# A change to a kernel

A Trainium2 kernel in Tile for eight cores. Each change is traced through the code before it is run; then its result is given, and at the end why.

## The inputs

From the reference program:

~~~python
kernel_name = 'mk_seq_preln_d1_jaxref_r8_923712'
_drawn_inputs = setup_float32
def setup_float32(seed: int=0):
    np.random.seed(seed)
    _w = jnp.asarray
    def _L0_attn_setup():
        import jax, jax.numpy as jnp
        import numpy as np
        D_MODEL = 128
        D_STATE = 16
        D_CONV = 4
        EXPAND = 2
        D_INNER = EXPAND * D_MODEL
        DT_RANK = (D_MODEL + 15) // 16
        BATCH = 2
        SEQLEN = 256
        key = jax.random.key(0)
        ks = jax.random.split(key, 8)
        s = lambda k, shape, scale: jax.random.normal(k, shape, dtype=jnp.float32) * scale
        return {'x': s(ks[0], (BATCH, SEQLEN, D_MODEL), 1.0), 'W_in': s(ks[1], (D_MODEL, 2 * D_INNER), D_MODEL ** (-0.5)), 'conv_w': s(ks[2], (D_INNER, 1, D_CONV), 0.3), 'conv_b': jnp.zeros((D_INNER,), dtype=jnp.float32), 'W_x': s(ks[3], (D_INNER, DT_RANK + 2 * D_STATE), D_INNER ** (-0.5)), 'W_dt': s(ks[4], (DT_RANK, D_INNER), 2.0 * DT_RANK ** (-0.5)), 'b_dt': s(ks[5], (D_INNER,), 0.1), 'A_log': jnp.log(jnp.tile(jnp.arange(1, D_STATE + 1, dtype=jnp.float32), (D_INNER, 1))), 'D': jnp.ones((D_INNER,), dtype=jnp.float32), 'W_out': s(ks[6], (D_INNER, D_MODEL), D_INNER ** (-0.5))}
    _L0_attn_in = _L0_attn_setup()
    def _L0_ffn_setup():
        import jax, jax.numpy as jnp
        import numpy as np
        B, T, C = (4, 256, 128)
        E, FF, TOPK = (8, 256, 2)
        key = jax.random.key(0)
        k1, k2, k3, k4 = jax.random.split(key, 4)
        s_in = 1.0 / np.sqrt(C)
        s_ff = 1.0 / np.sqrt(FF)
        return {'x': jax.random.normal(k1, (B, T, C), dtype=jnp.float32), 'gate_w': jax.random.normal(k2, (E, C), dtype=jnp.float32) * s_in, 'w1': jax.random.normal(k3, (E, FF, C), dtype=jnp.float32) * s_in, 'w2': jax.random.normal(k4, (E, C, FF), dtype=jnp.float32) * s_ff}
    _L0_ffn_in = _L0_ffn_setup()
    _d = {'L0_attn_x': _L0_attn_in['x'], 'L0_attn_W_in': _L0_attn_in['W_in'], 'L0_attn_conv_w': _L0_attn_in['conv_w'], 'L0_attn_conv_b': _L0_attn_in['conv_b'], 'L0_attn_W_x': _L0_attn_in['W_x'], 'L0_attn_W_dt': _L0_attn_in['W_dt'], 'L0_attn_b_dt': _L0_attn_in['b_dt'], 'L0_attn_A_log': _L0_attn_in['A_log'], 'L0_attn_D': _L0_attn_in['D'], 'L0_attn_W_out': _L0_attn_in['W_out'], 'L0_ffn_gate_w': _L0_ffn_in['gate_w'], 'L0_ffn_w1': _L0_ffn_in['w1'], 'L0_ffn_w2': _L0_ffn_in['w2']}
    _x0 = _d['L0_attn_x']
    _d['L0_attn_x'] = jax.random.normal(jax.random.fold_in(jax.random.key(0), 1), (32, 256, 128), dtype=_x0.dtype)
    del _x0
    return _d
def setup_float32(seed=0):
    import zlib
    import numpy as np
    out = dict(_drawn_inputs(seed))
    spreads = {'L0_attn_conv_b': (0.0, 0.1), 'L0_attn_D': (1.0, 0.2)}
    factors = {'L0_attn_b_dt': 3.332}
    for name, (base, spread) in spreads.items():
        noise = np.random.default_rng([zlib.crc32(name.encode()), seed]).standard_normal(out[name].shape)
        drawn = base * np.exp(spread * noise) if base else spread * noise
        out[name] = jnp.asarray(drawn.astype(out[name].dtype))
    for name, factor in factors.items():
        out[name] = (out[name] * factor).astype(out[name].dtype)
    return out
def setup_inputs():
    return {k: jnp.asarray(v).astype(jnp.bfloat16) for k, v in setup_float32(0).items()}
~~~

## The kernel

This version passes the check below.

~~~python
import concourse.bass as bass
import concourse.tile as tile
from concourse import mybir
from contextlib import ExitStack
F32 = mybir.dt.float32
BF = mybir.dt.bfloat16
AF = mybir.ActivationFunctionType
ALU = mybir.AluOpType
ET = mybir.EngineType
PSUM = bass.MemoryType.PSUM
NE = 8
NS = 16
UNITS = [(0, 1), (1, 2), (3, 1)]
def tok(ap, j):
    base = (j // 2) * 256
    return ap[:, base + j % 2:base + 256:2]
def input_shard_spec():
    return {"L0_attn_x": (("core_a", "core_b", "hbm"), None, None)}
def kernel(tc, ins, outs):
    nc = tc.nc
    out = outs[0]
    x_d = ins["L0_attn_x"]
    groups = [list(range(8))]
    nu = len(UNITS)
    with ExitStack() as es:
        cp = es.enter_context(tc.sbuf_pool(name="const", bufs=1))
        hp = es.enter_context(tc.sbuf_pool(name="head", bufs=2))
        wp = es.enter_context(tc.sbuf_pool(name="work", bufs=2))
        dp = es.enter_context(tc.tile_pool(name="dscr", bufs=1, space=bass.MemoryType.DRAM))
        pb = es.enter_context(tc.tile_pool(name="pb", bufs=3, space=PSUM))
        py = es.enter_context(tc.tile_pool(name="py", bufs=2, space=PSUM))
        pm = es.enter_context(tc.tile_pool(name="pm", bufs=3, space=PSUM))
        x_sb = {}
        for u, (s0, ns) in enumerate(UNITS):
            x_sb[u] = cp.tile([128, 2 * ns, 128], BF, name=f"x{u}")
        def load_x(u, eng):
            s0, ns = UNITS[u]
            eng.dma_start(out=x_sb[u][:].rearrange("p (s j) c -> p s (j c)", j=2),
                          in_=x_d[s0:s0 + ns, :, :].rearrange("s (p j) c -> p s (j c)", j=2))
        load_x(0, nc.sync)
        cw1 = cp.tile([1, 1024], BF, name="cw1")
        nc.scalar.dma_start(out=cw1[:], in_=ins["L0_attn_conv_w"][:, :, :].rearrange("d o k -> o (d k)"))
        w_in = cp.tile([128, 512], BF, name="w_in")
        nc.sync.dma_start(out=w_in[:], in_=ins["L0_attn_W_in"][:, :])
        a_log = cp.tile([128, 2, NS], BF, name="a_log")
        nc.scalar.dma_start(out=a_log[:], in_=ins["L0_attn_A_log"][:, :].rearrange("(j p) n -> p j n", p=128))
        smb = cp.tile([6, 128], BF, name="smb")
        for i, k in enumerate(["L0_attn_conv_b", "L0_attn_b_dt", "L0_attn_D"]):
            nc.sync.dma_start(out=smb[2 * i:2 * i + 2, :], in_=ins[k][:].rearrange("(j p) -> j p", p=128))
        load_x(1, nc.sync)
        w_x = cp.tile([128, 2, 40], BF, name="w_x")
        nc.sync.dma_start(out=w_x[:], in_=ins["L0_attn_W_x"][:, :].rearrange("(j p) n -> p j n", p=128))
        w_dt = cp.tile([8, 256], BF, name="w_dt")
        nc.sync.dma_start(out=w_dt[:], in_=ins["L0_attn_W_dt"][:, :])
        load_x(2, nc.sync)
        w_out = cp.tile([128, 2, 128], BF, name="w_out")
        gw = cp.tile([8, 128], BF, name="gw")
        w1 = cp.tile([128, NE, 2, 128], BF, name="w1")
        w2 = cp.tile([128, NE, 256], BF, name="w2")
        ones = cp.tile([128, 128], BF, name="ones")
        nc.vector.memset(ones[:], 1.0)
        ident = cp.tile([128, 128], BF, name="ident")
        nc.gpsimd.affine_select(out=ident[:], in_=ones[:], pattern=[[1, 128]], compare_op=ALU.is_equal,
                                fill=0.0, base=0, channel_multiplier=-1)
        mhalf = cp.tile([128, 4], F32, name="mhalf")
        nc.vector.memset(mhalf[:], -0.5)
        eps = cp.tile([128, 1], F32, name="eps")
        nc.vector.memset(eps[:], 1e-5)
        sm = cp.tile([128, 3, 2], F32, name="sm")
        negA = cp.tile([128, 2, NS], F32, name="negA")
        expA = cp.tile([128, 2, NS], F32, name="expA")
        wk = [cp.tile([128, 4, 128], BF, name=f"wk{i}") for i in range(2)]
        dD = cp.tile([128, 2, 128], BF, name="dD")
        gT = cp.tile([128, 8], BF, name="gT")
        w1T = cp.tile([128, NE, 256], BF, name="w1T")
        w2T = cp.tile([128, NE, 2, 128], BF, name="w2T")
        def warm(n, w=128):
            ps = pm.tile([128, 128], F32, name="ps_w", tag="mm")
            for i in range(n):
                nc.tensor.matmul(ps[:, 0:w], lhsT=ones[:], rhs=ones[:, 0:w], start=True, stop=True)
        S = {}
        for u, (s0, ns) in enumerate(UNITS):
            S[u] = dict(ntt=2 * ns, T=256 * ns, ns=ns, s0=s0, G=2 // ns)
        clk = {"A": 0.0, "V": 0.0, "P": 0.0, "T": 0.0}
        def E(e, dur, dep=0.0):
            clk[e] = max(clk[e], dep) + dur
            return clk[e] + 0.1
        def vec(n, fast=False):
            return 0.068 + n * (0.00052 if fast else 0.00104)
        def act(n, ptr=False):
            return (0.145 if ptr else 0.055) + n * 0.00083
        def pe(n):
            return n * 0.0005
        def copy(out_, in_, n, dep):
            if clk["A"] + act(n) < clk["V"] + vec(n):
                nc.scalar.copy(out_, in_)
                return E("A", act(n), dep)
            nc.vector.tensor_copy(out_, in_)
            return E("V", vec(n), dep)
        def ln_stats(u, src, tag, on_act, dep):
            ntt = S[u]["ntt"]
            st = wp.tile([128, ntt, 6], F32, name="st", tag="st" + tag)
            mv = wp.tile([128, ntt, 2], F32, name="mv", tag="mv" + tag)
            for j in range(ntt):
                nc.vector.bn_stats(out=st[:, j, :], in_=src[:, j, :])
            for j in range(ntt):
                nc.vector.bn_aggr(out=mv[:, j, :], in_=st[:, j, :])
            t = E("V", 0.28 * ntt + 0.1, dep)
            rs = wp.tile([128, ntt], F32, name="rstd", tag="rstd" + tag)
            if on_act:
                nc.scalar.activation(out=rs[:], in_=mv[:, :, 1], func=AF.Ln, bias=eps[:])
                nc.scalar.activation(out=rs[:], in_=rs[:], func=AF.Exp, scale=-0.5)
            else:
                nc.vector.tensor_scalar(out=rs[:], in0=mv[:, :, 1], scalar1=1e-5, scalar2=None, op0=ALU.add)
                nc.gpsimd.tensor_tensor(out=rs[:], in0=rs[:], in1=mhalf[:, 0:ntt], op=ALU.pow)
                t = E("P", 1.0, E("V", 0.07))
            return mv, rs, t
        def ln_apply(u, src, dst, mv, rs, dep):
            ntt = S[u]["ntt"]
            for j in range(ntt):
                nc.vector.tensor_scalar(out=dst[:, j, :], in0=src[:, j, :], scalar1=mv[:, j, 0:1],
                                        scalar2=rs[:, j:j + 1], op0=ALU.subtract, op1=ALU.mult)
            return E("V", 0.22 * ntt, dep)
        def head_a(u):
            d = S[u]
            ntt, ns = d["ntt"], d["ns"]
            mv, rs, t = ln_stats(u, x_sb[u], "a", u == 0, 0.0)
            yield t
            xln = hp.tile([128, ntt, 128], BF, name="xln", tag="xln", bufs=2)
            t = ln_apply(u, x_sb[u], xln, mv, rs, t)
            yield t
            xT = hp.tile([128, ns, 260], BF, name=f"xT{u}", bufs=1)
            nc.gpsimd.memset(xT[:, :, 0:4], 0.0)
            ps = pm.tile([128, ns, 256], BF, name="ps_t", tag="mm")
            for j in range(ntt):
                nc.tensor.transpose(ps[:, j // 2, (j % 2) * 128:(j % 2) * 128 + 128], xln[:, j, :], ident[:])
            t = E("T", pe(128 * ntt), t)
            yield t
            nc.vector.tensor_copy(xT[:, :, 4:260].rearrange("p s (q j) -> p s j q", j=2), ps[:].rearrange("p s (j q) -> p s j q", j=2))
            d["xT"] = xT
            yield E("V", vec(256 * ns), t)
        def head_u(u):
            d = S[u]
            ntt, T, ns, xT = d["ntt"], d["T"], d["ns"], d["xT"]
            uu = d["u"] = hp.tile([128, 2, T], BF, name=f"uu{u}", bufs=1)
            for dt in range(2):
                ps = pm.tile([128, T], F32, name="ps_c", tag="mm")
                for k in range(4):
                    nc.tensor.matmul(ps[:].rearrange("p (s t) -> p s t", s=ns), lhsT=wk[dt][:, k, :],
                                     rhs=xT[:, :, 1 + k:257 + k], start=(k == 0), stop=(k == 3))
                t = E("T", pe(4 * T))
                nc.scalar.activation(out=uu[:, dt, :], in_=ps[:], func=AF.Silu, bias=sm[:, 0, dt:dt + 1])
                t = E("A", act(T, True), t)
                yield t
        def head_r(u):
            d = S[u]
            T, ns = d["T"], d["ns"]
            d["rs"] = hp.tile([128, 2, T], BF, name=f"rs{u}", bufs=1)
            for dt in range(2):
                ps = pm.tile([128, T], F32, name="ps_r", tag="mm")
                nc.tensor.matmul(ps[:].rearrange("p (s t) -> p s t", s=ns), lhsT=w_in[:, 256 + dt * 128:384 + dt * 128],
                                 rhs=d["xT"][:, :, 4:260], start=True, stop=True)
                nc.scalar.activation(out=d["rs"][:, dt, :], in_=ps[:], func=AF.Silu)
                t = E("A", act(T), E("T", pe(T)))
                yield 0.0
        def head_x(u):
            d = S[u]
            ntt, T, uu = d["ntt"], d["T"], d["u"]
            ps = pm.tile([40, T], F32, name="ps_x", tag="mm")
            for dt in range(2):
                nc.tensor.matmul(ps[:], lhsT=w_x[:, dt, :], rhs=uu[:, dt, :], start=(dt == 0), stop=(dt == 1))
            psb = pm.tile([128, ntt, NS], F32, name="ps_B", tag="mm")
            for j in range(ntt):
                for dt in range(2):
                    nc.tensor.matmul(psb[:, j, :], lhsT=tok(uu[:, dt, :], j), rhs=w_x[:, dt, 8:24],
                                     start=(dt == 0), stop=(dt == 1))
            t = E("T", pe(2 * T) + 0.08 * ntt)
            yield t
            dbc = d["dbc"] = hp.tile([40, T], BF, name=f"dbc{u}", bufs=1)
            nc.vector.tensor_copy(dbc[:], ps[:])
            bt = d["bt"] = hp.tile([128, ntt, NS], BF, name=f"bt{u}", bufs=1)
            nc.vector.tensor_copy(bt[:], psb[:])
            t = E("V", vec(T) + 0.12, t)
            scr = dp.tile([NS, T], BF, name=f"scr{u}")
            nc.sync.dma_start(out=scr[:], in_=dbc[24:40, :])
            crep = d["crep"] = hp.tile([128, NS, T], BF, name=f"crep{u}", bufs=1)
            for q in range(4):
                nc.sync.dma_start(out=crep[:, 4 * q:4 * q + 4, :], in_=scr[4 * q:4 * q + 4, :].partition_broadcast(128))
            d["diag"] = hp.tile([128, ntt, NS, 128], BF, name=f"diag{u}", bufs=1)
            if u > 0:
                pool_q.append((u, diag_all(u, 4)))
            yield t
        def head_d(u):
            d = S[u]
            T, dbc = d["T"], d["dbc"]
            dl = d["dl_"] = hp.tile([128, 2, T], BF, name=f"dl{u}", bufs=1)
            for dt in range(2):
                ps = pm.tile([128, T], F32, name="ps_d", tag="mm")
                nc.tensor.matmul(ps[:], lhsT=w_dt[:, dt * 128:(dt + 1) * 128], rhs=dbc[0:8, :], start=True, stop=True)
                nc.scalar.activation(out=dl[:, dt, :], in_=ps[:], func=AF.Softplus, bias=sm[:, 1, dt:dt + 1])
                t = E("A", act(T, True), E("T", pe(T)))
                yield t
        def head_e(u):
            d = S[u]
            ntt, T, ns, dl = d["ntt"], d["T"], d["ns"], d["dl_"]
            du = hp.tile([128, 2, T], BF, name="du", tag="du", bufs=1)
            duT = d["duT"] = hp.tile([128, ntt, 256], BF, name=f"duT{u}", bufs=1)
            pst = pm.tile([128, ntt, 256], BF, name="ps_t2", tag="mm")
            for dt in range(2):
                nc.vector.tensor_tensor(out=du[:, dt, :], in0=dl[:, dt, :], in1=d["u"][:, dt, :], op=ALU.mult)
                for j in range(ntt):
                    nc.tensor.transpose(pst[:, j, dt * 128:(dt + 1) * 128], tok(du[:, dt, :], j), ident[:])
            for s in range(ns):
                nc.vector.memset(dl[:, :, s * 256:s * 256 + 1], 1e30)
            d["dl"] = dl
            t = E("V", 2 * vec(T, True) + 0.05)
            d["t_dl"] = t
            t = E("T", pe(T * 2), t)
            yield t
            t = copy(duT[:], pst[:], 2 * T, t)
            d["t_duT"] = t
            d["yg"] = hp.tile([128, 2, T], BF, name="yg")
            d["ready"] = True
            yield t
        def diag(u, n0, n1):
            d = S[u]
            for j in range(d["ntt"]):
                nc.gpsimd.affine_select(out=d["diag"][:, j, n0:n1, :], in_=d["bt"][:, j, n0:n1, None].to_broadcast([128, n1 - n0, 128]),
                                        pattern=[[0, n1 - n0], [1, 128]], compare_op=ALU.is_equal, fill=0.0, base=0,
                                        channel_multiplier=-1)
                d["t_diag"] = E("P", 0.1 + 0.122 * (n1 - n0))
                if j == d["ntt"] - 1:
                    d["ndiag"] = n1
                yield 0.0
        def diag_all(u, step):
            for n0 in range(0, NS, step):
                yield from diag(u, n0, n0 + step)
        STEPS = []
        for u in range(nu):
            for dt in range(2):
                for n in range(0, NS, S[u]["G"]):
                    STEPS.append((u, dt, n))
        NSTEP = len(STEPS)
        at_, bt_, ht_, yt = {}, {}, {}, {}
        hct = []
        ygq = []
        eptr = [0]
        def emit_exp():
            k = eptr[0]
            u, dt, n = STEPS[k]
            d = S[u]
            T, G = d["T"], d["G"]
            a = wp.tile([128, G, T], F32, name="a", tag="a", bufs=16)
            for i in range(G):
                nc.scalar.activation(out=a[:, i, :], in_=d["dl"][:, dt, :], func=AF.Exp, scale=negA[:, dt, n + i:n + i + 1])
            at_[k] = (a, E("A", G * (0.188 + 0.00083 * T), d["t_dl"]))
            eptr[0] += 1
        def emit_b(g):
            u, dt, n = STEPS[g]
            d = S[u]
            T, G = d["T"], d["G"]
            b = pb.tile([128, 512], F32, name="b", tag="b")
            for i in range(G):
                for j in range(d["ntt"]):
                    nc.tensor.matmul(tok(b[:, i * T:(i + 1) * T], j), lhsT=d["duT"][:, j, dt * 128:(dt + 1) * 128],
                                     rhs=d["diag"][:, j, n + i, :], start=True, stop=True)
            bt_[g] = (b, E("T", 0.25, max(d["t_duT"], d["t_diag"] if d["ndiag"] <= n + G else 0.0)))
        def emit_scan(g):
            h = wp.tile([128, 512], BF, name="h", tag="h", bufs=8)
            a, ta = at_.pop(g)
            b, tb = bt_.pop(g)
            nc.vector.tensor_tensor_scan(out=h[:], data0=a[:].rearrange("p g t -> p (g t)"), data1=b[:],
                                         initial=0.0, op0=ALU.mult, op1=ALU.add)
            ht_[g] = (h, E("V", 1.12, max(ta, tb)))
        def emit_hc(g):
            u, dt, n = STEPS[g]
            d = S[u]
            hc = wp.tile([128, 512], BF, name="hc", tag="hc", bufs=8)
            h, th = ht_.pop(g)
            if g < NSTEP - 3 and clk["P"] < clk["V"] + PLAG:
                eng = nc.gpsimd
                t = E("P", 1.11, th)
            else:
                eng = nc.vector
                t = E("V", 0.335, th)
            eng.tensor_tensor(out=hc[:], in0=h[:], in1=d["crep"][:, n:n + d["G"], :].rearrange("p g t -> p (g t)"), op=ALU.mult)
            hct.append((g, hc, t))
        def emit_y():
            g, hc, th = hct.pop(0)
            u, dt, n = STEPS[g]
            d = S[u]
            T, G = d["T"], d["G"]
            if n == 0:
                yt[(u, dt)] = py.tile([128, T], F32, name="y", tag="y")
            y = yt[(u, dt)]
            for i in range(G):
                nc.tensor.matmul(y[:], lhsT=ident[:], rhs=hc[:, i * T:(i + 1) * T], start=(n + i == 0), stop=False)
            t = E("T", pe(512), th)
            if n + G == NS:
                nc.tensor.matmul(y[:], lhsT=dD[:, dt, :], rhs=d["u"][:, dt, :], start=False, stop=True)
                t = E("T", pe(T))
                ygq.append((u, dt, t))
        def emit_yg():
            u, dt, t = ygq.pop(0)
            d = S[u]
            nc.vector.tensor_tensor(out=d["yg"][:, dt, :], in0=yt.pop((u, dt))[:], in1=d["rs"][:, dt, :], op=ALU.mult)
            t = E("V", vec(d["T"]), t)
            if dt == 1:
                tasks.append([t, mk_moe(u)])
        def tail_a(u):
            d = S[u]
            ntt, T = d["ntt"], d["T"]
            po = pm.tile([128, ntt, 128], F32, name="ps_o", tag="mm")
            for j in range(ntt):
                for dt in range(2):
                    nc.tensor.matmul(po[:, j, :], lhsT=tok(d["yg"][:, dt, :], j), rhs=w_out[:, dt, :],
                                     start=(dt == 0), stop=(dt == 1))
            t = E("T", pe(256 * ntt))
            yield t
            x1 = d["x1"] = hp.tile([128, ntt, 128], F32, name="x1")
            nc.vector.tensor_tensor(out=x1[:], in0=po[:], in1=x_sb[u][:], op=ALU.add)
            t = E("V", vec(128 * ntt), t)
            mv, rs, t = ln_stats(u, x1, "b", False, t)
            yield t
            xn = hp.tile([128, ntt, 128], BF, name="xn", tag="xln", bufs=2)
            t = ln_apply(u, x1, xn, mv, rs, t)
            yield t
            ps = pm.tile([128, T], BF, name="ps_t3", tag="mm")
            for j in range(ntt):
                nc.tensor.transpose(ps[:, j * 128:(j + 1) * 128], xn[:, j, :], ident[:])
            t = E("T", pe(T), t)
            yield t
            xnT = d["xnT"] = hp.tile([128, T], BF, name="xnT")
            t = copy(xnT[:], ps[:], T, t)
            yield t
            pr = pm.tile([128, ntt, NE], F32, name="ps_g", tag="mm")
            for j in range(ntt):
                nc.tensor.matmul(pr[:, j, :], lhsT=xnT[:, j * 128:(j + 1) * 128], rhs=gT[:], start=True, stop=True)
            d["pr"] = pr
            d["t_pr"] = E("T", 0.06 * ntt, t)
        def router(u):
            d = S[u]
            ntt = d["ntt"]
            sc = wp.tile([128, ntt, NE], F32, name="sc", tag="sc")
            nc.vector.tensor_copy(sc[:], d["pr"][:])
            mx = wp.tile([128, ntt, 8], F32, name="mx", tag="mx")
            rp = wp.tile([128, ntt, 8], F32, name="rp", tag="rp")
            for j in range(ntt):
                nc.vector.max(out=mx[:, j, :], in_=sc[:, j, :])
            ms = wp.tile([128, ntt], F32, name="ms", tag="ms")
            nc.vector.tensor_tensor(out=ms[:], in0=mx[:, :, 0], in1=mx[:, :, 1], op=ALU.add)
            ex = wp.tile([128, ntt, NE], F32, name="ex", tag="ex")
            nc.vector.scalar_tensor_tensor(out=ex[:], in0=ms[:, :, None].to_broadcast([128, ntt, NE]), scalar=-0.5, in1=sc[:],
                                           op0=ALU.mult, op1=ALU.add)
            nc.vector.memset(mx[:, :, 2:8], 3e38)
            d["t_ex"] = E("V", 0.4 + 0.1 * ntt, d["t_pr"])
            for j in range(ntt):
                nc.vector.match_replace(out=rp[:, j, :], in_to_replace=mx[:, j, :], in_values=sc[:, j, :], imm_value=-3e38)
            nc.vector.tensor_tensor(out=rp[:], in0=rp[:], in1=sc[:], op=ALU.not_equal)
            E("V", 0.1 + 0.15 * ntt)
            d.update(ex=ex, rp=rp)
        def gate_act(u):
            d = S[u]
            nc.scalar.activation(out=d["ex"][:], in_=d["ex"][:], func=AF.Tanh)
            d["t_ex"] = E("A", 0.2, d["t_ex"])
        def gate_fin(u):
            d = S[u]
            ex, rp = d["ex"], d["rp"]
            cw = d["cw"] = hp.tile([128, d["ntt"], NE], F32, name="cw")
            nc.vector.tensor_scalar(out=ex[:], in0=ex[:], scalar1=0.5, scalar2=0.5, op0=ALU.mult, op1=ALU.add)
            nc.vector.tensor_tensor(out=cw[:], in0=ex[:], in1=rp[:], op=ALU.mult)
            E("V", 0.25, d["t_ex"])
        def moe(u, free=False):
            d = S[u]
            ntt, T = d["ntt"], d["T"]
            ph, th = (pb, "b") if free else (pm, "mm")
            acc = py.tile([128, ntt, 128], F32, name="acc", tag="y")
            hs, pe_, ye, tt = {}, {}, {}, {}
            def up(e):
                hs[e] = wp.tile([128, 2, T], BF, name="hs", tag="hs", bufs=3)
                if T == 256:
                    ps = ph.tile([128, 2, T], F32, name="ps_h", tag=th)
                    for f in range(2):
                        nc.tensor.matmul(ps[:, f, :], lhsT=w1T[:, e, f * 128:(f + 1) * 128], rhs=d["xnT"][:], start=True, stop=True)
                    nc.scalar.activation(out=hs[e][:], in_=ps[:], func=AF.Silu)
                    tt[e] = E("A", act(2 * T), E("T", pe(2 * T)))
                else:
                    for f in range(2):
                        ps = ph.tile([128, T], F32, name="ps_h", tag=th)
                        nc.tensor.matmul(ps[:], lhsT=w1T[:, e, f * 128:(f + 1) * 128], rhs=d["xnT"][:], start=True, stop=True)
                        nc.scalar.activation(out=hs[e][:, f, :], in_=ps[:], func=AF.Silu)
                        tt[e] = E("A", act(T), E("T", pe(T)))
            def down(k):
                pe_[k] = pm.tile([128, ntt, 128], F32, name="ps_e", tag="mm")
                for j in range(ntt):
                    for f in range(2):
                        nc.tensor.matmul(pe_[k][:, j, :], lhsT=hs[k][:, f, j * 128:(j + 1) * 128], rhs=w2T[:, k, f, :],
                                         start=(f == 0), stop=(f == 1))
                hs.pop(k)
                return E("T", pe(T * 2), tt[k])
            def scale(k, t):
                ye[k] = wp.tile([128, ntt, 128], BF, name="ye", tag="ye", bufs=2)
                src = pe_.pop(k)
                if clk["A"] + 0.28 * ntt < clk["V"] + (0.0 if free else 1.0):
                    for j in range(ntt):
                        nc.scalar.activation(out=ye[k][:, j, :], in_=src[:, j, :], func=AF.Copy, scale=d["cw"][:, j, k:k + 1])
                    return E("A", 0.25 * ntt, t)
                nc.vector.tensor_tensor(out=ye[k][:], in0=src[:], in1=d["cw"][:, :, k:k + 1].to_broadcast([128, ntt, 128]), op=ALU.mult)
                return E("V", vec(128 * ntt), t)
            up(0)
            router(u)
            gate_act(u)
            up(1)
            t = down(0)
            yield t
            gate_fin(u)
            for k in range(NE):
                t = scale(k, t)
                if k + 2 < NE:
                    up(k + 2)
                if k + 1 < NE:
                    t2 = down(k + 1)
                yield max(t, t2) if k + 1 < NE else t
                nc.tensor.matmul(acc[:], lhsT=ident[:], rhs=ye.pop(k)[:], start=(k == 0), stop=(k == NE - 1))
                E("T", pe(T), t)
                if k + 1 < NE:
                    t = t2
            ob = d["ob"] = hp.tile([128, ntt, 128], BF, name="ob")
            t = clk["T"] + 0.1
            yield t
            nc.vector.tensor_tensor(out=ob[:], in0=acc[:], in1=d["x1"][:], op=ALU.add)
            E("V", vec(128 * ntt), t)
        def send(u):
            d = S[u]
            ntt, ns, s0 = d["ntt"], d["ns"], d["s0"]
            ev = cp.tile([128, 8, ntt * 128], BF, name=f"ev{u}")
            ob = d["ob"]
            with tc.collective(replica_groups=groups, shared_outs=[ev[:]], sems=1) as cc:
                (rv,) = cc.sems
                cc.remote_dma_broadcast_einops(ev[:], ob[:].rearrange("p j c -> p (j c)"), remote_sem=rv, repeat="R p f -> S p R f")
                cc.wait_inc(rv, 16, acquire=[ev[:]])
            ov = out[:, :, :].rearrange("(r s) l c -> r s l c", r=8)
            for s in range(ns):
                nc.sync.dma_start(out=ov[:, s0 + s, :, :].rearrange("r (p j) c -> p r (j c)", j=2),
                                  in_=ev[:, :, s * 256:(s + 1) * 256])
        def setup_a():
            nc.scalar.preload_act_table_set("natural_log_exp_and_others")
        def setup_b():
            nc.scalar.activation(out=expA[:], in_=a_log[:], func=AF.Exp)
            nc.scalar.preload_act_table(AF.Silu)
        def setup_k():
            for dt in range(2):
                pc = pm.tile([128, 128, 4], F32, name="ps_cw", tag="mm")
                nc.tensor.matmul(pc[:].rearrange("p d k -> p (d k)"), lhsT=ones[0:1, :], rhs=cw1[:, dt * 512:(dt + 1) * 512], start=True, stop=True)
                nc.vector.tensor_tensor(out=wk[dt][:], in0=pc[:].rearrange("p d k -> p k d"), in1=w_in[:, None, dt * 128:(dt + 1) * 128].to_broadcast([128, 4, 128]), op=ALU.mult)
                yield 0.0
        def setup_s():
            pg = pm.tile([128, 6], BF, name="ps_sm", tag="mm")
            nc.tensor.transpose(pg[:], smb[:], ident[0:6, 0:6])
            nc.vector.tensor_copy(sm[:].rearrange("p i j -> p (i j)"), pg[:])
        def setup_c():
            nc.sync.dma_start(out=w_out[:], in_=ins["L0_attn_W_out"][:, :].rearrange("(j p) c -> p j c", p=128))
            nc.sync.dma_start(out=gw[:], in_=ins["L0_ffn_gate_w"][:, :])
            nc.sync.dma_start(out=w1[:], in_=ins["L0_ffn_w1"][:, :, :].rearrange("e (j p) c -> p e j c", p=128))
            nc.sync.dma_start(out=w2[:], in_=ins["L0_ffn_w2"][:, :, :].rearrange("e c f -> c e f"))
        def setup_w():
            pg = pm.tile([128, 8], BF, name="ps_gt", tag="mm")
            nc.tensor.transpose(pg[:], gw[:], ident[0:8, 0:8])
            nc.scalar.copy(gT[:], pg[:])
            E("A", 0.2)
            yield 0.0
            for q in range(4):
                ps = pm.tile([128, 2, 256], BF, name="ps_w1", tag="mm")
                for i in range(2):
                    for f in range(2):
                        nc.tensor.transpose(ps[:, i, f * 128:(f + 1) * 128], w1[:, 2 * q + i, f, :], ident[:])
                t = copy(w1T[:, 2 * q:2 * q + 2, :], ps[:], 512, E("T", pe(512)))
                yield t
            for q in range(4):
                ps = pm.tile([128, 2, 2, 128], BF, name="ps_w2", tag="mm")
                for i in range(2):
                    for f in range(2):
                        nc.tensor.transpose(ps[:, i, f, :], w2[:, 2 * q + i, f * 128:(f + 1) * 128], ident[:])
                t = copy(w2T[:, 2 * q:2 * q + 2, :, :], ps[:], 512, E("T", pe(512)))
                yield t
        def run(gn):
            for _ in gn:
                pass
        def table(*_):
            E("A", 1.283)
        def mk_head(u, pre, post):
            yield from head_a(u)
            yield ("burst", 8)
            table()
            for gn in pre:
                yield from gn
            yield from head_u(u)
            for gn in post:
                yield from gn
            yield from head_x(u)
            table()
            yield from head_d(u)
            table()
            yield "end"
            yield from head_e(u)
        def mk_moe(u):
            last = u == nu - 1
            yield from tail_a(u)
            if u == 0:
                yield from head_a(2)
            yield ("burst", 12)
            table()
            yield from moe(u, last)
            if u == 0:
                yield from head_u(2)
                yield from head_x(2)
                yield from head_r(2)
                table()
                yield from head_d(2)
                table()
                yield "end"
                yield from head_e(2)
            else:
                yield "end"
            send(u)
        def mk_first():
            yield from head_a(1)
            yield ("burst", 8)
            table()
            yield from head_r(0)
            yield from head_u(1)
            yield from head_x(1)
            yield from head_r(1)
            table()
            yield from head_d(1)
            table()
            yield "end"
            yield from head_e(1)
            yield from setup_w()
        PLAG = 1.5
        burst = [None]
        gcur = [0]
        tasks = []
        pool_q = []
        def advance(task):
            r = next(task[1], "done")
            if r == "done":
                tasks.remove(task)
                return False
            if r == "end":
                burst[0] = None
                r = 0.0
            if isinstance(r, tuple):
                task.append(r[1])
                r = 0.0
            task[0] = r
            return True
        def pump(task, now):
            while True:
                if len(task) > 2:
                    if burst[0] is None and (eptr[0] == NSTEP or eptr[0] - gcur[0] >= task[2] or "dl" not in S[STEPS[eptr[0]][0]]):
                        burst[0] = task
                        task.pop()
                    else:
                        return
                if task[0] > now:
                    return
                if not advance(task):
                    return
        def can_exp():
            return eptr[0] < NSTEP and "dl" in S[STEPS[eptr[0]][0]]
        with tc.manual_schedule(engines={ET.Activation, ET.PE, ET.DVE, ET.Pool}):
            warm(24)
            setup_a()
            ha = head_a(0)
            next(ha)
            setup_b()
            sk = setup_k()
            next(ha)
            next(sk)
            next(ha)
            next(ha)
            run(sk)
            run(ha)
            setup_s()
            run(head_u(0))
            run(head_x(0))
            setup_c()
            run(diag(0, 0, 2))
            run(head_d(0))
            nc.vector.tensor_scalar(out=negA[:], in0=expA[:], scalar1=-1.0, scalar2=None, op0=ALU.mult)
            for dt in range(2):
                nc.vector.tensor_scalar(out=dD[:, dt, :], in0=ident[:], scalar1=sm[:, 2, dt:dt + 1], scalar2=None, op0=ALU.mult)
            run(head_e(0))
            run(diag(0, 2, 4))
            for e in clk:
                clk[e] = 0.0
            S[0].update(t_dl=0.0, t_duT=0.0, t_diag=0.0, ndiag=4)
            pool_q.append((0, (x for n0 in range(4, 16, 2) for x in diag(0, n0, n0 + 2))))
            tasks.append([1.2, mk_first()])
            bptr = 0
            g = 0
            while g < NSTEP or ht_ or hct or ygq:
                gcur[0] = g
                now = clk["V"]
                if burst[0] is None:
                    while can_exp() and eptr[0] - g < 15 and (clk["A"] < now + 1.2 or eptr[0] <= g + 1):
                        emit_exp()
                for task in list(tasks):
                    pump(task, now)
                while pool_q and clk["P"] < now + 0.6:
                    if next(pool_q[0][1], "done") == "done":
                        pool_q.pop(0)
                while bptr < min(g + 3, NSTEP):
                    u, dt, n = STEPS[bptr]
                    if bptr > g and not S[u].get("ready"):
                        break
                    guard = 0
                    while not S[u].get("ready"):
                        for task in list(tasks):
                            pump(task, 1e9)
                        guard += 1
                        assert guard < 50
                    while S[u].get("ndiag", 0) < n + S[u]["G"]:
                        if next(pool_q[0][1], "done") == "done":
                            pool_q.pop(0)
                    emit_b(bptr)
                    bptr += 1
                if g < NSTEP:
                    while eptr[0] <= g:
                        emit_exp()
                    emit_scan(g)
                    if g - 1 >= 0:
                        emit_hc(g - 1)
                elif g - 1 in ht_:
                    emit_hc(g - 1)
                now = clk["V"]
                while hct and (hct[0][2] <= now + 0.2 or g >= NSTEP or len(hct) > 5):
                    emit_y()
                while ygq and (ygq[0][2] <= now + 0.2 or g >= NSTEP):
                    emit_yg()
                g += 1
            gcur[0] = NSTEP
            while tasks:
                task = min(tasks, key=lambda t: t[0])
                if len(task) > 2:
                    if burst[0] is None or burst[0] is task:
                        burst[0] = task
                        task.pop()
                    else:
                        task[0] = min(t[0] for t in tasks if t is not task) + 1e-3
                        continue
                advance(task)
~~~

## The check

Each version is built for the chip and then run in the instruction-level simulator with its race detector on. The run must end, and the outputs must be finite and agree with the reference within bounds. A version can fail by a data race, a semaphore race, a deadlock, NaN or inf, wrong values, a read of memory that it has not written, or a refusal by the build. The simulator fills memory that was never written with NaN and refuses most reads of bytes that still belong to an earlier tile. Tile gives a tile its slot at its first write; tiles of one tag take their slots in the order in which the code first writes them, while other ready work may be reordered; a deadlock over slots is found when the kernel is built.

## Change 1, to the kernel above

~~~diff
--- before.py
+++ after.py
@@ -71,6 +71,8 @@
         expA = cp.tile([128, 2, NS], F32, name="expA")
         wk = [cp.tile([128, 4, 128], BF, name=f"wk{i}") for i in range(2)]
         dD = cp.tile([128, 2, 128], BF, name="dD")
+        wxT = cp.tile([8, 256], BF, name="wxT")
+        wxd = cp.tile([128, 2, 256], BF, name="wxd")
         gT = cp.tile([128, 8], BF, name="gT")
         w1T = cp.tile([128, NE, 256], BF, name="w1T")
         w2T = cp.tile([128, NE, 2, 128], BF, name="w2T")
@@ -91,8 +93,12 @@
             return (0.145 if ptr else 0.055) + n * 0.00083
         def pe(n):
             return n * 0.0005
-        def copy(out_, in_, n, dep):
-            if clk["A"] + act(n) < clk["V"] + vec(n):
+        def act_free(cost):
+            if eptr[0] >= NSTEP or gcur[0] < 0:
+                return clk["A"] + cost < clk["V"] + (0.6 if gcur[0] < NSTEP else 0.0)
+            return eptr[0] - gcur[0] >= 7 and clk["A"] < clk["V"] + 1.0
+        def copy(out_, in_, n, dep, force=None):
+            if (act_free(act(n) - vec(n)) if force is None else force == "A"):
                 nc.scalar.copy(out_, in_)
                 return E("A", act(n), dep)
             nc.vector.tensor_copy(out_, in_)
@@ -166,39 +172,41 @@
         def head_x(u):
             d = S[u]
             ntt, T, uu = d["ntt"], d["T"], d["u"]
-            ps = pm.tile([40, T], F32, name="ps_x", tag="mm")
-            for dt in range(2):
-                nc.tensor.matmul(ps[:], lhsT=w_x[:, dt, :], rhs=uu[:, dt, :], start=(dt == 0), stop=(dt == 1))
             psb = pm.tile([128, ntt, NS], F32, name="ps_B", tag="mm")
             for j in range(ntt):
                 for dt in range(2):
                     nc.tensor.matmul(psb[:, j, :], lhsT=tok(uu[:, dt, :], j), rhs=w_x[:, dt, 8:24],
                                      start=(dt == 0), stop=(dt == 1))
-            t = E("T", pe(2 * T) + 0.08 * ntt)
-            yield t
-            dbc = d["dbc"] = hp.tile([40, T], BF, name=f"dbc{u}", bufs=1)
-            nc.vector.tensor_copy(dbc[:], ps[:])
+            t = E("T", 0.08 * ntt)
+            ps = pm.tile([NS, T], F32, name="ps_x", tag="mm")
+            for dt in range(2):
+                nc.tensor.matmul(ps[:], lhsT=w_x[:, dt, 24:40], rhs=uu[:, dt, :], start=(dt == 0), stop=(dt == 1))
+            t2 = E("T", pe(2 * T))
+            yield t
             bt = d["bt"] = hp.tile([128, ntt, NS], BF, name=f"bt{u}", bufs=1)
             nc.vector.tensor_copy(bt[:], psb[:])
-            t = E("V", vec(T) + 0.12, t)
+            E("V", 0.12, t)
+            d["diag"] = hp.tile([128, ntt, NS, 128], BF, name=f"diag{u}", bufs=1)
+            if u > 0:
+                pool_q.append((u, diag_all(u, 4)))
+            dbc = hp.tile([NS, T], BF, name=f"dbc{u}", bufs=1)
+            t = copy(dbc[:], ps[:], T, t2, "V" if u == 0 else None)
             scr = dp.tile([NS, T], BF, name=f"scr{u}")
-            nc.sync.dma_start(out=scr[:], in_=dbc[24:40, :])
+            nc.sync.dma_start(out=scr[:], in_=dbc[:])
             crep = d["crep"] = hp.tile([128, NS, T], BF, name=f"crep{u}", bufs=1)
             for q in range(4):
                 nc.sync.dma_start(out=crep[:, 4 * q:4 * q + 4, :], in_=scr[4 * q:4 * q + 4, :].partition_broadcast(128))
-            d["diag"] = hp.tile([128, ntt, NS, 128], BF, name=f"diag{u}", bufs=1)
-            if u > 0:
-                pool_q.append((u, diag_all(u, 4)))
             yield t
         def head_d(u):
             d = S[u]
-            T, dbc = d["T"], d["dbc"]
+            T, uu = d["T"], d["u"]
             dl = d["dl_"] = hp.tile([128, 2, T], BF, name=f"dl{u}", bufs=1)
             for dt in range(2):
                 ps = pm.tile([128, T], F32, name="ps_d", tag="mm")
-                nc.tensor.matmul(ps[:], lhsT=w_dt[:, dt * 128:(dt + 1) * 128], rhs=dbc[0:8, :], start=True, stop=True)
+                for j in range(2):
+                    nc.tensor.matmul(ps[:], lhsT=wxd[:, j, dt * 128:(dt + 1) * 128], rhs=uu[:, j, :], start=(j == 0), stop=(j == 1))
                 nc.scalar.activation(out=dl[:, dt, :], in_=ps[:], func=AF.Softplus, bias=sm[:, 1, dt:dt + 1])
-                t = E("A", act(T, True), E("T", pe(T)))
+                t = E("A", act(T, True), E("T", pe(2 * T)))
                 yield t
         def head_e(u):
             d = S[u]
@@ -207,6 +215,8 @@
             duT = d["duT"] = hp.tile([128, ntt, 256], BF, name=f"duT{u}", bufs=1)
             pst = pm.tile([128, ntt, 256], BF, name="ps_t2", tag="mm")
             for dt in range(2):
+                if dt == 1 and u == 0:
+                    warm(6)
                 nc.vector.tensor_tensor(out=du[:, dt, :], in0=dl[:, dt, :], in1=d["u"][:, dt, :], op=ALU.mult)
                 for j in range(ntt):
                     nc.tensor.transpose(pst[:, j, dt * 128:(dt + 1) * 128], tok(du[:, dt, :], j), ident[:])
@@ -217,7 +227,7 @@
             d["t_dl"] = t
             t = E("T", pe(T * 2), t)
             yield t
-            t = copy(duT[:], pst[:], 2 * T, t)
+            t = copy(duT[:], pst[:], 2 * T, t, "V" if u == 0 else None)
             d["t_duT"] = t
             d["yg"] = hp.tile([128, 2, T], BF, name="yg")
             d["ready"] = True
@@ -375,38 +385,43 @@
             ntt, T = d["ntt"], d["T"]
             ph, th = (pb, "b") if free else (pm, "mm")
             acc = py.tile([128, ntt, 128], F32, name="acc", tag="y")
+            W = 2 if T == 256 else 1
             hs, pe_, ye, tt = {}, {}, {}, {}
-            def up(e):
-                hs[e] = wp.tile([128, 2, T], BF, name="hs", tag="hs", bufs=3)
-                if T == 256:
-                    ps = ph.tile([128, 2, T], F32, name="ps_h", tag=th)
+            def up(k):
+                for e in range(W * k, W * k + W):
+                    hs[e] = wp.tile([128, 2, T], BF, name="hs", tag="hs", bufs=6)
                     for f in range(2):
-                        nc.tensor.matmul(ps[:, f, :], lhsT=w1T[:, e, f * 128:(f + 1) * 128], rhs=d["xnT"][:], start=True, stop=True)
-                    nc.scalar.activation(out=hs[e][:], in_=ps[:], func=AF.Silu)
-                    tt[e] = E("A", act(2 * T), E("T", pe(2 * T)))
-                else:
-                    for f in range(2):
-                        ps = ph.tile([128, T], F32, name="ps_h", tag=th)
-                        nc.tensor.matmul(ps[:], lhsT=w1T[:, e, f * 128:(f + 1) * 128], rhs=d["xnT"][:], start=True, stop=True)
-                        nc.scalar.activation(out=hs[e][:, f, :], in_=ps[:], func=AF.Silu)
-                        tt[e] = E("A", act(T), E("T", pe(T)))
+                        if W == 1 or f == 0:
+                            ps = ph.tile([128, W, T], F32, name="ps_h", tag=th)
+                        nc.tensor.matmul(ps[:, f % W, :], lhsT=w1T[:, e, f * 128:(f + 1) * 128], rhs=d["xnT"][:], start=True, stop=True)
+                        t = E("T", pe(T))
+                        if W == 1:
+                            nc.scalar.activation(out=hs[e][:, f, :], in_=ps[:, 0, :], func=AF.Silu)
+                            tt[k] = E("A", act(T), t)
+                    if W == 2:
+                        nc.scalar.activation(out=hs[e][:], in_=ps[:], func=AF.Silu)
+                        tt[k] = E("A", act(2 * T), t)
             def down(k):
-                pe_[k] = pm.tile([128, ntt, 128], F32, name="ps_e", tag="mm")
-                for j in range(ntt):
-                    for f in range(2):
-                        nc.tensor.matmul(pe_[k][:, j, :], lhsT=hs[k][:, f, j * 128:(j + 1) * 128], rhs=w2T[:, k, f, :],
-                                         start=(f == 0), stop=(f == 1))
-                hs.pop(k)
-                return E("T", pe(T * 2), tt[k])
+                pe_[k] = pm.tile([128, ntt, W, 128], F32, name="ps_e", tag="mm")
+                for w in range(W):
+                    e = W * k + w
+                    for j in range(ntt):
+                        for f in range(2):
+                            nc.tensor.matmul(pe_[k][:, j, w, :], lhsT=hs[e][:, f, j * 128:(j + 1) * 128], rhs=w2T[:, e, f, :],
+                                             start=(f == 0), stop=(f == 1))
+                    hs.pop(e)
+                return E("T", pe(T * 2 * W), tt[k])
             def scale(k, t):
-                ye[k] = wp.tile([128, ntt, 128], BF, name="ye", tag="ye", bufs=2)
+                ye[k] = wp.tile([128, ntt, W, 128], BF, name="ye", tag="ye", bufs=2)
                 src = pe_.pop(k)
-                if clk["A"] + 0.28 * ntt < clk["V"] + (0.0 if free else 1.0):
+                if act_free(0.25 * ntt * W - 0.6):
                     for j in range(ntt):
-                        nc.scalar.activation(out=ye[k][:, j, :], in_=src[:, j, :], func=AF.Copy, scale=d["cw"][:, j, k:k + 1])
-                    return E("A", 0.25 * ntt, t)
-                nc.vector.tensor_tensor(out=ye[k][:], in0=src[:], in1=d["cw"][:, :, k:k + 1].to_broadcast([128, ntt, 128]), op=ALU.mult)
-                return E("V", vec(128 * ntt), t)
+                        for w in range(W):
+                            nc.scalar.activation(out=ye[k][:, j, w, :], in_=src[:, j, w, :], func=AF.Copy, scale=d["cw"][:, j, W * k + w:W * k + w + 1])
+                    return E("A", 0.25 * ntt * W, t)
+                nc.vector.tensor_tensor(out=ye[k][:], in0=src[:], in1=d["cw"][:, :, W * k:W * k + W, None].to_broadcast([128, ntt, W, 128]), op=ALU.mult)
+                return E("V", vec(512), t)
+            K = NE // W
             up(0)
             router(u)
             gate_act(u)
@@ -414,16 +429,18 @@
             t = down(0)
             yield t
             gate_fin(u)
-            for k in range(NE):
+            for k in range(K):
                 t = scale(k, t)
-                if k + 2 < NE:
+                if k + 2 < K:
                     up(k + 2)
-                if k + 1 < NE:
+                if k + 1 < K:
                     t2 = down(k + 1)
-                yield max(t, t2) if k + 1 < NE else t
-                nc.tensor.matmul(acc[:], lhsT=ident[:], rhs=ye.pop(k)[:], start=(k == 0), stop=(k == NE - 1))
-                E("T", pe(T), t)
-                if k + 1 < NE:
+                yield max(t, t2) if k + 1 < K else t
+                y_ = ye.pop(k)
+                for w in range(W):
+                    nc.tensor.matmul(acc[:], lhsT=ident[:], rhs=y_[:, :, w, :], start=(k == 0 and w == 0), stop=(k == K - 1 and w == W - 1))
+                E("T", pe(512), t)
+                if k + 1 < K:
                     t = t2
             ob = d["ob"] = hp.tile([128, ntt, 128], BF, name="ob")
             t = clk["T"] + 0.1
@@ -458,6 +475,17 @@
             pg = pm.tile([128, 6], BF, name="ps_sm", tag="mm")
             nc.tensor.transpose(pg[:], smb[:], ident[0:6, 0:6])
             nc.vector.tensor_copy(sm[:].rearrange("p i j -> p (i j)"), pg[:])
+        def setup_x():
+            pg = pm.tile([8, 256], BF, name="ps_wx", tag="mm")
+            for j in range(2):
+                nc.tensor.transpose(pg[:, j * 128:(j + 1) * 128], w_x[:, j, 0:8], ident[:])
+            nc.vector.tensor_copy(wxT[:], pg[:])
+            yield 0.0
+            px = pm.tile([128, 2, 256], F32, name="ps_wxd", tag="mm")
+            for j in range(2):
+                nc.tensor.matmul(px[:, j, :], lhsT=wxT[:, j * 128:(j + 1) * 128], rhs=w_dt[:], start=True, stop=True)
+            nc.vector.tensor_copy(wxd[:], px[:])
+            yield 0.0
         def setup_c():
             nc.sync.dma_start(out=w_out[:], in_=ins["L0_attn_W_out"][:, :].rearrange("(j p) c -> p j c", p=128))
             nc.sync.dma_start(out=gw[:], in_=ins["L0_ffn_gate_w"][:, :])
@@ -488,21 +516,9 @@
                 pass
         def table(*_):
             E("A", 1.283)
-        def mk_head(u, pre, post):
-            yield from head_a(u)
-            yield ("burst", 8)
-            table()
-            for gn in pre:
-                yield from gn
-            yield from head_u(u)
-            for gn in post:
-                yield from gn
-            yield from head_x(u)
-            table()
-            yield from head_d(u)
-            table()
-            yield "end"
-            yield from head_e(u)
+        def tail_warm(n):
+            if gcur[0] >= NSTEP:
+                warm(n)
         def mk_moe(u):
             last = u == nu - 1
             yield from tail_a(u)
@@ -513,9 +529,11 @@
             yield from moe(u, last)
             if u == 0:
                 yield from head_u(2)
-                yield from head_x(2)
+                hx = head_x(2)
+                yield next(hx)
                 yield from head_r(2)
                 table()
+                yield from hx
                 yield from head_d(2)
                 table()
                 yield "end"
@@ -524,28 +542,37 @@
                 yield "end"
             send(u)
         def mk_first():
+            setup_c()
             yield from head_a(1)
-            yield ("burst", 8)
+            yield ("burst", 7)
             table()
             yield from head_r(0)
             yield from head_u(1)
-            yield from head_x(1)
+            hx = head_x(1)
+            yield next(hx)
             yield from head_r(1)
             table()
+            yield from hx
             yield from head_d(1)
             table()
             yield "end"
             yield from head_e(1)
-            yield from setup_w()
+            while gcur[0] < 18:
+                yield "wait"
+            for t in setup_w():
+                yield "wait"
         PLAG = 1.5
         burst = [None]
-        gcur = [0]
+        gcur = [-1]
         tasks = []
         pool_q = []
         def advance(task):
             r = next(task[1], "done")
             if r == "done":
                 tasks.remove(task)
+                return False
+            if r == "wait":
+                task[0] = 0.0
                 return False
             if r == "end":
                 burst[0] = None
@@ -578,20 +605,26 @@
             sk = setup_k()
             next(ha)
             next(sk)
+            warm(8)
             next(ha)
             next(ha)
             run(sk)
             run(ha)
             setup_s()
+            warm(4)
             run(head_u(0))
+            run(setup_x())
             run(head_x(0))
-            setup_c()
             run(diag(0, 0, 2))
+            warm(8)
+            nc.vector.tensor_scalar(out=negA[:], in0=expA[:], scalar1=-1.0, scalar2=None, op0=ALU.mult)
+            for dt in range(2):
+                nc.vector.tensor_scalar(out=dD[:, dt, :], in0=ident[:], scalar1=sm[:, 2, dt:dt + 1], scalar2=None, op0=ALU.mult)
             run(head_d(0))
-            nc.vector.tensor_scalar(out=negA[:], in0=expA[:], scalar1=-1.0, scalar2=None, op0=ALU.mult)
-            for dt in range(2):
-                nc.vector.tensor_scalar(out=dD[:, dt, :], in0=ident[:], scalar1=sm[:, 2, dt:dt + 1], scalar2=None, op0=ALU.mult)
+            warm(4)
+            nc.scalar.preload_act_table(AF.Exp)
             run(head_e(0))
+            warm(4)
             run(diag(0, 2, 4))
             for e in clk:
                 clk[e] = 0.0
~~~

### Trace

1. The diff in order:
- `wxT` and `wxd` join the bufs=1 const pool.
- `act_free` replaces the test in `copy`, which gains `force`.
- `head_x` computes B first, and C alone as `ps [16, T]`.
- `head_d` accumulates two matmuls over `wxd`.
- `head_e` adds `warm(6)` and a forced copy.
- `moe` works on pairs of experts (W=2) when T=256; `hs` goes to 6 bufs; the `pe_` and `ye` shapes change.
- `setup_x` is new. `mk_head` goes, and `tail_warm` is added without a call.
- `mk_moe` and `mk_first` run `head_r` between the two halves of `head_x`.
- `setup_c` moves into `mk_first`.
- `setup_w` starts at step 18, one piece per "wait".
- `gcur` starts at -1.
- Warms and a table preload are added, and the `negA`/`dD` code moves up.

2. SBUF growth: `hs` +3*2048, `wxT` 512, `wxd` 1024. Summed with 32-byte rounding.
- Const: 15,936 through `expA`, `wk` 2048, `dD` 512, `wxT`+`wxd` 1536, `gT` 32, `w1T`+`w2T` 8192, `ev` 16,384. Total 44,640.
- Head: `xln` 2048, `xT` 2144, `uu` 4096, `rs` 4096, `dbc` 2048, `bt` 256, `crep` 32,768, `diag` 32,768, `dl` 4096, `du` 2048, `duT` 4096, `yg` 4096, `x1` 4096, `xnT` 2048, `cw` 256, `ob` 2048. Total 103,008.
- Work: stats 640, `a` 32,768, `h`+`hc` 16,384, router 1088, `hs` 12,288, `ye` 2048. Total 65,216.
- The sum is 212,864. The Trainium skill's SBUF page gives about 208 KiB (212,992) usable on trn2. It fits by 128 bytes, so any hidden constant would matter. This stays a residual risk.

3. PSUM sizes. The pools hold 3+2+3 = 8 banks. `pe_` is 2*2*128*4 = 2048 B for W=2 and 4*1*128*4 = 2048 for W=1. `ps_h` is 2*256*4 or 512*4 = 2048. `ps_wxd` is 2048. Each fits one bank.

4. Is `wxd` the right product? `wxT[r, j*128+p]` = `w_x[p,j,r]`. `px[:, j, :]` with `lhsT=wxT[:, j*128:...]` and `rhs=w_dt[:]` sums over the 8 ranks and gives `W_x[:, 0:8] @ W_dt` for rows j*128+p. `head_d` contracts it with `uu[:, j, :]`, j=0 starting and j=1 stopping, so the result is the same dt projection. Only the bf16 rounding point moves. `run(setup_x())` precedes `head_d(0)`, and `w_x` and `w_dt` are loaded before it. The two `start=True` matmuls share a bank but use different columns, and neither accumulates later; the Trainium skill's PSUM page says `first_mm` clears bits, not data. Closed.

5. `head_x`: columns 24:40 now land on partitions 0–15, and `scr[:] <- dbc[:]` matches [16, T]. No remaining line reads `d["dbc"]`. `diag` needs `bt`, which is written just before `pool_q.append`. Closed.

6. Pair indices: `up(k)` makes experts 2k and 2k+1. `down(k)` reads `hs[e]` and `w2T[:, e]` and pops both. `scale` uses `cw[:, :, 2k:2k+2, None]`, three free dims, on VectorE with one PSUM input, which is legal. `acc` starts at k=0, w=0 and stops at k=3, w=1. With W=1, K=8 and the old behaviour returns. At most six `hs` tiles are in use (0–5 before `down(1)`), and the first two are already consumed by then. Closed.

7. Are `gT`, `w1T` and `w2T` written before `mk_moe(0)` reads them? Unit 0 has 16 steps. `head_e(1)` is forced by g=16 at the latest, so the pieces come at g=18 (`gT`), 19–22 (`w1T`) and 23–26 (`w2T` pairs 0–3), and `mk_first` is pumped ahead of `mk_moe`. On the other side, `hc(15)` is emitted at g=16. `emit_yg` for dt=1 falls at about g=17, since its `t` includes the 0.384 of PE time beyond `hc`.

8. The task's `t` is clk V + 0.1, above the next `now`, so `tail_a` begins near g=19. VectorE or GpSimd work returns a time above `now`, which limits progress. Roughly: 19 stats, 20 ln_apply, 21 transposes and the `gT` matmul with the stats of `head_a(2)`, 22 ln_apply, 23 xT copy, 24 burst and `moe`. At g=24 `w1T` is complete and `w2T` pairs 0 and 1 are out, enough for `down(0)` and even `down(1)` in the same pump. Later `down(k)` moves at about one per step, behind pairs 2 and 3. Starting one step sooner still meets pair 0 at 23. The margin is small but it holds.

9. Can the slots deadlock? `next(hx)` leaves `psb` and `ps` unread while `head_r` takes two "mm" tiles from three slots. Slots come from a free pool: the third slot is written by PE, read by a Silu on ScalarE, freed and taken again. That chain needs no later VectorE instruction. `pr` is held likewise across `head_a(2)`, `setup_w` pieces and the two `ps_h` tiles of `up(0)`, leaving two slots that cycle through copies already in order. `pst` with `warm(6)` leaves one slot spare. No cycle appears.

10. Do the generators end? "wait" makes `advance` return False, so `pump` leaves. From g=18 on the loop proceeds, well before NSTEP=64. For unit 2 the burst condition holds through `"dl" not in S[...]` once `eptr` reaches 48, so the guard loop can force it. `copy` before the main loop is forced to "V" for u=0, and `eptr` and `gcur` exist by then.

11. Moved lines: `negA` reads `expA` from `setup_b`, and `dD` reads `sm` from `setup_s`; both are earlier. `setup_c` runs in the first pump of `mk_first`, ahead of the `w_out`, `gw`, `w1` and `w2` readers. `warm` writes only its own tile, with operands from `ones`. Closed.

12. Weighing: the riskiest new access is `w2T` in `down(k)`, closed by `while gcur[0] < 18` with one piece per step ahead of `moe`. The SBUF total leaves 128 bytes, which makes a refusal by the build the main alternative. A pass is the forecast.

Verdict before the run: it passes the check (chance of passing: 70 in 100).

### Result

The version was refused by the build.

~~~text
ValueError: Not enough space for pool "work" with 63.6875 kb per partition, max_allocated=0 in MemoryType.SB. There was 63.65625 kb per partition left
Pool allocated at kernel.py:37
~~~

## Trying a fix

The message puts pool "work" at 63.6875 kb per partition, with 63.65625 kb left for it: 65,216 against 65,184 bytes, so 32 bytes are missing. Step 2 counted 65,216 for this pool correctly, and 147,648 for "const" and "head". It set their sum against 212,992, but 65,184 plus 147,648 is 212,832, so 160 bytes of that allowance are not available. The change added 1536 bytes in `wxT` and `wxd` and 6144 in `bufs=6` of `hs`. A repair has to free 32 bytes. `hs` has room: `up(0)` and `up(1)` hold four tiles, `down(0)` reads two of them before `up(2)` writes two more, and later rounds repeat this. Five slots keep one spare and free 2048 bytes, while the pairs and the new matmuls stay.

~~~diff
--- before.py
+++ after.py
@@ -390,5 +390,5 @@
             def up(k):
                 for e in range(W * k, W * k + W):
-                    hs[e] = wp.tile([128, 2, T], BF, name="hs", tag="hs", bufs=6)
+                    hs[e] = wp.tile([128, 2, T], BF, name="hs", tag="hs", bufs=5)
                     for f in range(2):
                         if W == 1 or f == 0:
~~~

"work" falls to 63,168 bytes, 2016 below the space left. Expert 5 reuses the slot of expert 0, whose readers in `down(0)` stand before `up(2)` on TensorE, so no slot cycle arises; a burst keeps two `moe` generators apart. The remaining risk is a fault that the refusal hid, mainly the order of `setup_w` against `moe`, or the three "mm" slots. Both hold when followed through the code. Chance of passing: 84 in 100.

The patched version passed the check.

The run confirms that the pools now fit and that the order of `hs` tiles passes the check; the patched version was not run on a chip. The patch cures the overflow and gives up one of the six `hs` slots. Dropping to `bufs=4` would also fit, though that was not run: at most four of these tiles are held, since `down(k + 1)` precedes `up(k + 3)`.

## Why change 1 failed

All tiles of one tag share slots sized to the largest, which is the pool's documented rule. Unit 1 has T=512, so each `hs` slot is 2*512*2 = 2048 bytes, even though a T=256 tile needs 1024. Before the change three such slots took 6144 bytes, and the kernel had 7648 bytes to spare by the build's figures. The change grew the pools by 7680.

On a chip. The build refuses this version, so no program exists and nothing reaches a chip.

The trace in hindsight. Step 2 went wrong only at its end. Its pool totals recount correctly, but it concluded "It fits by 128 bytes", treating the approximate figure of "about 208 KiB (212,992)" as exact. No printed tile accounts for the difference between that figure and the space the build had.

The step did say that any hidden constant would matter, and step 12 named a refusal by the build as the main alternative, yet it still forecast a pass at 70.

The `bufs=6` line with slots sized for T=512 was visible, including that half of every slot is unused when T=256. Step 6 counted the six `hs` tiles written before `down(1)` and noted that the first two are consumed by then. It did not go on to say that only four are held at once, since `down(0)` comes before `up(2)`. That lower count is the room that the patched version uses. The schedule claims in steps 7 to 9 could not be tested by the refused build; the patched version, with the same schedule code, passed the check.

To carry over. When a change raises `bufs` on a tag whose tiles differ in size, multiply by the largest tile. If the sum comes within a few hundred bytes of an approximate SBUF limit, do not count the fit as shown: the space that the build has may be smaller than the figure, here by 160 bytes.
